# A change to a kernel

A Trainium2 kernel in Tile. Each change is traced through the code before it is run; then its result is given, and at the end why.

## The inputs

From the reference program:

~~~python
kernel_name = 'mk_gnn_resnorm_d1_gnn_r8_91c47e'
~~~

The reference program's inputs, by name, type and shape:

~~~text
x: float32 [6250, 128]
src: int32 [106250]
dst: int32 [106250]
edge_attr_64: float32 [106250, 64]
edge_weight: float32 [106250]
node_vec: float32 [6250]
L0_gnn_time_w: float32 [32]
L0_gnn_time_b: float32 [32]
L0_gnn_Wq1: float32 [128, 128]
L0_gnn_bq1: float32 [128]
L0_gnn_Wk1: float32 [128, 128]
L0_gnn_bk1: float32 [128]
L0_gnn_Wv1: float32 [128, 128]
L0_gnn_bv1: float32 [128]
L0_gnn_We1: float32 [96, 128]
L0_gnn_Ws1: float32 [128, 128]
L0_gnn_bs1: float32 [128]
L0_gnn_Wq2: float32 [128, 128]
L0_gnn_bq2: float32 [128]
L0_gnn_Wk2: float32 [128, 128]
L0_gnn_bk2: float32 [128]
L0_gnn_Wv2: float32 [128, 128]
L0_gnn_bv2: float32 [128]
L0_gnn_We2: float32 [96, 128]
L0_gnn_Ws2: float32 [128, 128]
L0_gnn_bs2: float32 [128]
L0_gnn_bn_g: float32 [128]
L0_gnn_bn_b: float32 [128]
~~~

## The kernel

This version passes the check below. Parts that the changes do not touch are left out, as marked.

~~~python
from contextlib import ExitStack
import concourse.bass as bass
import concourse.tile as tile
from concourse import mybir
from concourse._compat import with_exitstack
F32 = mybir.dt.float32
I32 = mybir.dt.int32
AF = mybir.ActivationFunctionType
OP = mybir.AluOpType
AX = mybir.AxisListType
P = 128
D = 128
H = 2
C = D // H
MSG = 64
TD = 32
ED = TD + MSG
# ... lines 18 to 34 left out
T = 8
CE = T * P
NN = P // H
NQ = 4
GN = NN // NQ
GH = P // NQ
QE = CE // NQ
NC = 104
NG = NQ * NC
EW = ED + 1
BITS = 8
PAD = 1 << 13
EC = ED + 2 * BITS
FW = 1 + D + EC
APART = 2.0 ** 120
# ... lines 50 to 55 stand in the diff
            time_w, time_b, conv1, conv2, bn_g, bn_b, out):
    nc = tc.nc
    N = x.shape[0]
    E = src.shape[0]
    NB = -(-N // P)
    NP = NB * P
    NF = N // P
    NR = N - NF * P
    EP = next(p for p in range(P, 0, -1) if E % p == 0)
    EC = E // EP
    G = E // GE + NB
    const = ctx.enter_context(tc.tile_pool(name="const", bufs=1))
    dram = ctx.enter_context(tc.tile_pool(name="dram", bufs=1, space=bass.MemoryType.DRAM))
# ... lines 69 to 80 left out
    before = const.tile([P, P], F32, name="before")
    nc.vector.tensor_scalar(before, jp, 0.0, None, op0=OP.is_gt)
# ... lines 83 to 87 left out
    nc.vector.tensor_scalar(row1, row, 1.0, None, op0=OP.add)
    def bcast(name, ap, n):
        t = const.tile([P, n], F32, name=name)
        nc.sync.dma_start(t, bass.AP(tensor=ap.tensor, offset=ap.offset, ap=[[0, P], [1, n]]))
# ... lines 92 to 96 left out
    order = ctx.enter_context(ExitStack())
    op = order.enter_context(tc.tile_pool(name="order", bufs=1))
# ... lines 99 to 115 left out
    for c, w in ((1, conv1), (2, conv2)):
# ... lines 117 to 120 left out
        for i, m in enumerate("kvs"):
            nc.sync.dma_start(wkvs[:, i, :], w["W" + m])
            b = w["b" + m]
            nc.sync.dma_start(bkvs[:, i, :], bass.AP(tensor=b.tensor, offset=b.offset, ap=[[0, P], [1, D]]))
# ... lines 125 to 128 left out
        nc.vector.tensor_scalar(bqs, bq, 1.0 / C ** 0.5, None, op0=OP.mult)
        wt[c] = (wq, bqs, wkvs, bkvs, we)
    tw = bcast("tw", time_w, TD)
    tb = bcast("tb", time_b, TD)
# ... lines 133 to 149 left out
    nc.vector.tensor_scalar(lo1, lo_i, 1.0, None, op0=OP.add)
    srcf = op.tile([EP, EC], F32, name="srcf")
    nc.vector.tensor_copy(srcf, srci)
    with tc.tile_pool(name="ow", bufs=2) as ow, tc.tile_pool(name="ops", bufs=1, space=bass.MemoryType.PSUM) as ops:
        per = op.tile([EP, NB], F32, name="per")
        for b in range(NB):
            oh = ow.tile([EP, EC], F32, name="oh")
            nc.vector.tensor_scalar(oh, hi, float(b), None, op0=OP.is_equal, op1=OP.add, accum_out=per[:, b:b + 1])
# ... lines 158 to 162 left out
        nc.vector.tensor_scalar(ng_i, tot, float(GE - 1), None, op0=OP.add)
# ... lines 164 to 168 left out
        nc.vector.tensor_tensor_scan(sgi, ones[:, :NB], ng, 0.0, OP.mult, OP.add)
# ... lines 170 to 172 left out
        nc.vector.scalar_tensor_tensor(off, sg[:EP], float(GE), pre, op0=OP.mult, op1=OP.add)
# ... lines 174 to 177 left out
        for b in range(NB):
            nc.vector.scalar_tensor_tensor(blk, gi, sg[:, b:b + 1], blk, op0=OP.is_ge, op1=OP.add)
        rows = const.tile([P, G], I32, name="rows")
        nc.vector.tensor_scalar(rows, blk, float(P), row, op0=OP.mult, op1=OP.add)
        same = const.tile([P, G], F32, name="same")
# ... lines 183 to 185 left out
        nc.vector.tensor_scalar(fresh, same, 1.0, -LOWEST, op0=OP.subtract, op1=OP.mult)
        posf = op.tile([EP, EC], F32, name="posf")
        nc.vector.memset(posf, -1.0)
        for b in range(NB):
# ... lines 190 to 192 left out
            nc.vector.tensor_tensor_scan(run, ones[:EP, 0:1].to_broadcast([EP, EC]), oh, off[:, b:b + 1],
                                         OP.mult, OP.add)
# ... lines 195 to 218 left out
    with tc.tile_pool(name="pw", bufs=2) as pw, tc.tile_pool(name="pps", bufs=2, space=bass.MemoryType.PSUM) as pps:
# ... lines 220 to 229 left out
    with tc.tile_pool(name="rw", bufs=3) as rwp:
        for j0 in range(0, EC, ecols):
# ... lines 232 to 237 left out
            for j in range(ecols):
                s = nc.gpsimd.indirect_dma_start(
                    out=rec_d, out_offset=bass.IndirectOffsetOnAxis(ap=pos[:, j0 + j:j0 + j + 1], axis=0),
# ... lines 241 to 246 left out
    def encode(r, kv, work):
        def t3(name):
            return work.tile([P, GT, TD], F32, name=name)
        shape = [P, GT, TD]
# ... lines 251 to 256 left out
        nc.vector.tensor_scalar(k, arg, INV_2PI, ROUND, op0=OP.mult, op1=OP.add)
        nc.vector.tensor_scalar(k, k, ROUND, None, op0=OP.subtract)
        for part in (PI_A, PI_B, PI_C):
            nc.vector.scalar_tensor_tensor(arg, k, -part, arg, op0=OP.mult, op1=OP.add)
# ... lines 261 to 263 left out
        nc.vector.tensor_scalar(h, z, COS[-1], None, op0=OP.mult)
        for a in COS[-2:0:-1]:
            nc.vector.scalar_tensor_tensor(h, h, a, z, op0=OP.add, op1=OP.mult)
        nc.scalar.activation(r[:, :, :TD], h, AF.Copy, bias=COS[0])
    def conv(c, kv_d, qt_d, agg_d):
        we = wt[c][4]
        w = 2 * D + (c == 1)
        with ExitStack() as cs:
            load = cs.enter_context(tc.tile_pool(name=f"load{c}", bufs=3))
            work = cs.enter_context(tc.tile_pool(name=f"work{c}", bufs=3))
            state = cs.enter_context(tc.tile_pool(name=f"state{c}", bufs=2))
            p_tr = cs.enter_context(tc.tile_pool(name=f"p_tr{c}", bufs=3, space=bass.MemoryType.PSUM))
            p_s = cs.enter_context(tc.tile_pool(name=f"p_s{c}", bufs=2, space=bass.MemoryType.PSUM))
            p_pt = cs.enter_context(tc.tile_pool(name=f"p_pt{c}", bufs=2, space=bass.MemoryType.PSUM))
            p_av = cs.enter_context(tc.tile_pool(name=f"p_av{c}", bufs=1, space=bass.MemoryType.PSUM))
            m = state.tile([P, H], F32, name="m")
            nc.vector.memset(m, LOWEST)
            den = state.tile([P, H], F32, name="den")
            nc.vector.memset(den, 0.0)
            acc = state.tile([P, H, C], F32, name="acc")
            nc.vector.memset(acc, 0.0)
            def front(g):
                rowsg = rows[:, g:g + 1]
                eat = load.tile([ED, GE], F32, name="eat")
                if c == 1:
                    r = load.tile([P, GT, TD + RW], F32, name="r")
                    nc.sync.dma_start(r[:, :, TD:], rec_d[g * GE:(g + 1) * GE, :].rearrange("(t p) d -> p t d", p=P))
# ... lines 291 to 294 left out
                qt = load.tile([P, P], F32, name="qt")
                nc.gpsimd.indirect_dma_start(out=qt, out_offset=None, in_=qt_d,
                                             in_offset=bass.IndirectOffsetOnAxis(ap=rowsg, axis=0))
                kv = load.tile([P, GT, w], F32, name="kv")
                for t in range(GT):
                    nc.gpsimd.indirect_dma_start(out=kv[:, t, :], out_offset=None, in_=kv_d,
                                                 in_offset=bass.IndirectOffsetOnAxis(ap=srcs[:, g, t:t + 1], axis=0))
# ... lines 302 to 323 left out
                nc.vector.tensor_scalar(mask, pd, row1, MASKED, op0=OP.not_equal, op1=OP.mult)
                return qt, kve, kt, mask
            def back(g, qt, kve, kt, mask):
                nonlocal m, den, acc
                rowsg = rows[:, g:g + 1]
                s = work.tile([P, H, GE], F32, name="s")
                top = work.tile([P, H], F32, name="top")
                for h in range(H):
                    ps = p_s.tile([P, GE], F32, name="ps")
                    nc.tensor.matmul(ps, qt[h * C:(h + 1) * C, :], kt[h * C:(h + 1) * C, :], start=True, stop=True)
                    nc.vector.tensor_tensor_reduce(s[:, h, :], ps, mask, 1.0, MASKED, OP.add, OP.max,
                                                   top[:, h:h + 1])
                mp = work.tile([P, H], F32, name="mp")
                nc.vector.tensor_scalar(mp, m, same[:, g:g + 1], fresh[:, g:g + 1], op0=OP.mult, op1=OP.add)
# ... lines 338 to 348 left out
                for h in range(H):
                    nc.scalar.activation(s[:, h, :], s[:, h, :], AF.Exp, bias=neg[:, h:h + 1],
                                         accum_out=sums[:, h:h + 1])
# ... lines 352 to 360 left out
                den = state.tile([P, H], F32, name="den")
# ... lines 362 to 364 left out
                acc = state.tile([P, H, C], F32, name="acc")
                nc.vector.tensor_mul(acc, old, keep[:, :, None].to_broadcast([P, H, C]))
                nc.vector.tensor_add(acc, acc, pv)
                inv = work.tile([P, H], F32, name="inv")
                nc.vector.tensor_scalar(inv, den, 1e-30, None, op0=OP.max)
                nc.vector.reciprocal(inv, inv)
                res = work.tile([P, D], F32, name="res")
                nc.vector.tensor_mul(res.rearrange("p (h c) -> p h c", h=H), acc,
                                     inv[:, :, None].to_broadcast([P, H, C]))
                nc.gpsimd.indirect_dma_start(out=agg_d, out_offset=bass.IndirectOffsetOnAxis(ap=rowsg, axis=0),
                                             in_=res, in_offset=None)
# ... lines 376 to 380 left out
    with ExitStack() as bs:
        one = bs.enter_context(tc.tile_pool(name="bn1", bufs=1))
        pw = bs.enter_context(tc.tile_pool(name="bnw", bufs=2))
        pps = bs.enter_context(tc.tile_pool(name="bnp", bufs=2, space=bass.MemoryType.PSUM))
# ... lines 385 to 395 left out
        nc.vector.tensor_reduce(mu, hT[:, :N], AX.X, OP.add)
        nc.vector.tensor_scalar(mu, mu, 1.0 / N, None, op0=OP.mult)
# ... lines 398 to 400 left out
        nc.scalar.activation(sq, hT[:, :N], AF.Square, accum_out=var)
        nc.vector.tensor_scalar(var, var, 1.0 / N, EPS, op0=OP.mult, op1=OP.add)
# ... lines 403 to 413 left out
    with tc.tile_pool(name="ln", bufs=2) as ln:
        nb = 7
        for b0 in range(0, NB, nb):
# ... lines 417 to 422 left out
            mean = ln.tile([P, nb], F32, name="mean")[:, :n]
            nc.vector.tensor_reduce(mean, y, AX.X, OP.add)
            nc.vector.tensor_scalar(mean, mean, 1.0 / D, None, op0=OP.mult)
            nc.vector.tensor_sub(y, y, mean[:, :, None].to_broadcast(shape))
# ... lines 427 to 429 left out
            nc.vector.tensor_reduce(var, sq, AX.X, OP.add)
            nc.vector.tensor_scalar(var, var, 1.0 / D, EPS, op0=OP.mult, op1=OP.add)
# ... lines 432 to 441 left out
def load_features(nc, pl, x, node_vec):
    N = x.shape[0]
# ... lines 444 to 463 left out
def room(nc, pl, const, c, w, brief=None):
    wq, wk = ((brief or const).tile([P, D], F32, name=f"{name}{c}") for name in ("fwq", "fwk"))
    web, ws = (const.tile([P, D], F32, name=f"{name}{c}") for name in ("fwe", "fws"))
    bq, bk = (const.tile([P, 1], F32, name=f"{name}{c}") for name in ("fbq", "fbk"))
    nc.gpsimd.memset(web[:32], 0.0)
    pl.raw[c] = (wq, wk, web, bq, bk)
    pl.web[c] = web
    pl.ws[c] = ws
    return ((wq, w["Wq"]), (wk, w["Wk"]), (web[P - EW:P - 1], w["We"]), (bq, w["bq"].rearrange("(p a) -> p a", a=1)),
            (bk, w["bk"].rearrange("(p a) -> p a", a=1)), (web[P - 1:], w["bv"].rearrange("(a d) -> a d", a=1)),
# ... lines 474 to 478 left out
def broadcast(nc, const, name, ap, n):
    t = const.tile([P, n], F32, name=name)
    nc.sync.dma_start(t, bass.AP(tensor=ap.tensor, offset=ap.offset, ap=[[0, P], [1, n]]))
# ... lines 482 to 492 left out
def matrices(nc, pl, c, const, bank, brief=None):
    wq, wk, web, bq, bk = pl.raw[c]
    turned = []
    for i, w in enumerate((wq, wk, web)):
        pt = bank()
# ... lines 498 to 508 left out
    for i, kt in enumerate((wkt, wett)):
        for h in range(H):
            r = slice(h * C, (h + 1) * C)
            pm = bank()
# ... lines 513 to 515 left out
            pb = bank()
            nc.tensor.matmul(pb[:, 0:1], kt[r, :], bq[r, :], start=True, stop=True)
            b = const.tile([P, 1], F32, name=f"fb{c}{h}{i}")
            nc.vector.tensor_scalar(b, pb[:, 0:1], -1.0 / C ** 0.5, None, op0=OP.mult)
# ... lines 520 to 523 left out
def codes(nc, pl, const, mw, bank):
# ... lines 525 to 528 left out
    nc.vector.tensor_scalar(cn[:, ED:ED + BITS], bits, 0.0, APART, op0=OP.not_equal, op1=OP.mult)
    nc.vector.tensor_scalar(cn[:, ED + BITS:EC], bits, 0.0, APART, op0=OP.is_equal, op1=OP.mult)
    pt = bank()
# ... lines 532 to 534 left out
def tables(nc, pl, c, fT, b0, work, bank):
    o = work.tile([P, GE, H, 2], F32, name="fo", tag="fo", bufs=1)
    for i, (a, b) in enumerate(pl.mats[c]):
        pg = bank()
        pl.step = nc.tensor.matmul(pg, a, fT, start=True, stop=True)
        if i == 2 * H:
# ... lines 541 to 543 left out
        elif i < H:
            nc.scalar.activation(o[:, :, i, 0], pg, AF.Identity, bias=b)
        else:
            nc.vector.scalar_tensor_tensor(
                o[:, :, i - H, 1].rearrange("p (b n) -> p b n", n=P), pg.rearrange("p (b n) -> p b n", n=P), b,
                pl.code[:, None, :].to_broadcast([P, GE // P, P]), op0=OP.add, op1=OP.add)
        if i == 2 * H - 1:
# ... lines 551 to 569 left out
def ordered(ctx: ExitStack, tc: tile.TileContext, pl, x, dst, edge_attr_64, conv2, bn_g, bn_b, out):
    nc = tc.nc
    N = x.shape[0]
# ... lines 573 to 575 left out
    ident, wv, web, tw, tb = pl.ident, pl.wv, pl.web, pl.tw, pl.tb
    const = ctx.enter_context(tc.tile_pool(name="fconst", bufs=1))
    dram = ctx.enter_context(tc.tile_pool(name="fdram", bufs=1, space=bass.MemoryType.DRAM))
    h_d = dram.tile([N + NN, D], F32, name="h_d")
    hn_d = dram.tile([N, D], F32, name="hn_d")
    at_round = [0]
    stats = const.tile([P, -(-N // GE), 6], F32, name="fstats")
    res_d = dram.tile([NP, D], F32, name="res_d")
    enc_d = dram.tile([NC, P, T * TD], F32, name="enc_d")
    et_d = dram.tile([NC, EC, CE], F32, name="et_d")
    xT = pl.xT = const.tile([P, NP], F32, name="fxT")
    def bounds(j):
        return max(0, N - GN * (NG - j)), min(N - GN if j % NQ else N - NN, GN * j)
# ... lines 589 to 597 left out
    def targets():
# ... lines 599 to 601 left out
        for i in range(1, NQ):
            nc.vector.tensor_scalar(lane[:, 2:3], lane[:, 0:1], GH * i - 0.5, -float(GH), op0=OP.is_gt, op1=OP.mult)
# ... lines 604 to 611 left out
        pg = pl.bank().rearrange("p (i c) -> p i c", c=P)
# ... lines 613 to 616 left out
        nc.vector.tensor_scalar(none, pg[:, 1, :NC], float(H), own, op0=OP.mult, op1=OP.is_le)
        nc.vector.tensor_scalar(target, pg[:, 0, :NC], float(H), own, op0=OP.mult, op1=OP.add)
        nc.vector.scalar_tensor_tensor(target, none, float(P), target, op0=OP.mult, op1=OP.add)
    AHEAD = 4
    SINGLE, LATE = 43, 85
    def encoded(j):
        return j - 3 if SINGLE <= j < LATE else j - 2
    RAW = 6
    hidden = list(range(-(-N // GE)))
    def conv(c, extra, first_blocks=None):
        cs = ExitStack()
        load = cs.enter_context(tc.tile_pool(name=f"fload{c}", bufs=6 if c else AHEAD + 3))
        work = cs.enter_context(tc.tile_pool(name=f"fwork{c}", bufs=2))
        small = cs.enter_context(tc.tile_pool(name=f"fsmall{c}", bufs=3))
# ... lines 631 to 638 stand in the diff
        outgoing = []
        def send(n=1):
            for _ in range(min(n, len(outgoing))):
                to, rows = outgoing.pop(0)
                nc.sync.dma_start(to, rows)
        groups = [slice(g * GH, (g + 1) * GH) for g in range(NQ)]
        norm = [None, None, None]
        done = []
        def fetch(k):
            s = ch[k] = Plan()
            s.behind = ch.get(k - 1)
            if c:
                send()
            s.nb = []
            for j in range(NQ * k, NQ * k + NQ):
# ... lines 654 to 660 stand in the diff
            else:
                e0 = k * CE + whole * P
                nc.vector.memset(f[:, whole:], 0.0)
                nc.sync.dma_start(f[:, :whole, attr], edge_attr_64[k * CE:e0, :].rearrange("(t p) d -> p t d", p=P))
                nc.sync.dma_start(f[:E - e0, whole, attr], edge_attr_64[e0:, :])
            if c:
                nc.vector.memset(f[:, :, D + EW:1 + D + EW], 1.0)
            else:
                bits = small.tile([P, T, BITS], I32, name="fbits")
                nc.vector.tensor_tensor(bits, pl.dsts[:, :, k:k + 1].to_broadcast([P, T, BITS]),
                                        pl.bitm[:, None, :].to_broadcast([P, T, BITS]), OP.bitwise_and)
                nc.vector.tensor_scalar(f[:, :, D + EW:D + EW + BITS], bits, 0.0, None, op0=OP.is_equal)
                nc.vector.tensor_scalar(f[:, :, D + EW + BITS:], bits, float(NN), None, op0=OP.min)
            s.tab = load.tile([P, NN * H, 2], F32, name="ftab")
            for g, r in enumerate(groups):
                nc.sync.dma_start(s.tab[:, r], pl.tab_d[c][:, bass.ds(s.nb[g], GN)].rearrange("p n h w -> p (n h) w"))
            if c == 0:
                s.skip = load.tile([P, NN], F32, name="fsk", bufs=AHEAD + 4)
                nc.sync.dma_start(s.skip, pl.skip_d[:, bass.ds(s.nb[0], NN)])
            if c:
                s.z = load.tile([P, T, TD], F32, name="fz", bufs=AHEAD)
# ... lines 682 to 688 stand in the diff
            f = ch[k].f
            for t in rows:
                if k == NC - 1 and t > whole:
                    continue
                row = nc.gpsimd.indirect_dma_start(
                    out=f[:, t, (1 if c else 0):1 + D], out_offset=None, in_=(h_d[:N, :] if k < RAW else hn_d) if c else pl.xv_d,
                    in_offset=bass.IndirectOffsetOnAxis(ap=pl.srcs[:, t, k:k + 1], axis=0))
                if behind is not None:
                    tc.add_manual_dep(row.ins, behind.ins.name, together, reason="the row gathers of a chunk keep TensorE's pace")
                    behind = None
        shape = [P, T, TD]
        def lead(k):
            return 3 if c else AHEAD
        def yield_first(bring):
            if not c:
                bring(range(T))
                return
            bring(range(5))
            bring(range(5, T), pl.step)
            first_blocks()
        def hide(n):
            step = None
            for b0 in hidden[:n]:
                step = put_rows(hn_d, b0, *turned_rows(b0, small.tile([P, GE // P, P], F32, name="fhn", bufs=4)))
            del hidden[:n]
            return step
        args, turned = [], []
        def encode(k):
            s = ch[k]
            if not args:
                args.append(work.tile([P, 2, T, TD], F32, name="farg"))
            arg = args[0][:, len(args) - 1]
            args.append(k)
            rel = work.tile([P, T], F32, name="frel")
# ... lines 723 to 726 left out
            nc.vector.tensor_scalar(turn, arg, INV_2PI, 0.25, op0=OP.mult, op1=OP.add)
            nc.vector.tensor_scalar(turn, turn, ROUND, ROUND, op0=OP.add, op1=OP.subtract)
            for part in (PI_A, PI_B, PI_C):
                nc.vector.scalar_tensor_tensor(arg, turn, -part, arg, op0=OP.mult, op1=OP.add)
            nc.vector.tensor_scalar(arg, arg, -3 * HALF_PI, HALF_PI, op0=OP.max, op1=OP.min)
        def sine():
            arg, *of = args
            args.clear()
            z = work.tile([P, 2, T, TD], F32, name="fzs")
            nc.scalar.activation(z[:, :len(of)], arg[:, :len(of)], AF.Sin, bias=qpi)
            turned.extend((k, z[:, i]) for i, k in enumerate(of))
        def place():
            for k, z in turned:
                nc.vector.tensor_copy(ch[k].f[:, :, 1 + D:1 + D + TD], z)
                nc.sync.dma_start(enc_d[k].rearrange("p (t d) -> p t d", d=TD), z)
            turned.clear()
        def turn_in(k, u):
            s = ch[k]
            if u == 0:
                s.ft = work.tile([P, CE], F32, name="fft")
                if c == 0:
                    s.et = work.tile([EC, CE], F32, name="fet")
            px = p_tr.tile([P, GE], F32, name="fpx", tag="tr")
            for t in range(4):
                last = nc.tensor.transpose(px[:, t * P:(t + 1) * P], s.f[:, u * 4 + t, 1:1 + D], ident)
            if c and k < RAW:
                nc.scalar.activation(s.ft[:, u * GE:(u + 1) * GE], px, AF.Relu, bias=pl.shift, scale=pl.scale)
            else:
                nc.scalar.copy(s.ft[:, u * GE:(u + 1) * GE], px)
            if c:
                return last
            pe = p_tr.tile([P, GE], F32, name="fpe", tag="tr")
            for t in range(4):
                last = nc.tensor.transpose(pe[:EC, t * P:(t + 1) * P], s.f[:, u * 4 + t, 1 + D:], ident)
            nc.scalar.copy(s.et[:, u * GE:(u + 1) * GE], pe[:EC])
            if u:
                nc.sync.dma_start(et_d[k], s.et)
            return last
        def score(k):
            s = ch[k]
            n = len(window(k, 0)) * P
            s.ps = p_s.tile([P, GE], F32, name="fps")[:, :n]
            todo = []
            for g, r in enumerate(groups):
                tiles, at = window(k, g), 0
                for own in (False, True):
                    part = [t for t in tiles if (t >= 0) == own]
                    for i in range(2 if part else 0):
                        todo.append((at, g, r, s if own else s.behind, i, tiles.index(part[0]) * P, part[0] % T * P, len(part) * P))
                        at += len(part) * P
            steps = []
            for _, _, r, of, i, to, at, n in sorted(todo, key=lambda one: one[:2]):
                kd = EC if i else D
                steps.append(nc.tensor.matmul(s.ps[r, to:to + n], s.tab[:kd, r, i], (of.et if i else of.ft)[:kd, at:at + n],
                                              start=i == 0, stop=i == 1))
            half, step = steps[NQ - 1], steps[-1]
            return half, step
        def lowest(k):
            s = ch[k]
            low = small.tile([P, 1], F32, name="flow")
            nc.vector.tensor_reduce(low, s.ps, AX.X, OP.min)
            s.bias = small.tile([P, 1], F32, name="fm")
            nc.vector.tensor_scalar(s.bias, low, HIGHEST, None, op0=OP.min)
        def weigh(k):
            s = ch[k]
            s.s = work.tile([P, GE], F32, name="fs")
            nc.scalar.activation(s.s[:, :s.ps.shape[1]], s.ps, AF.Exp, bias=s.bias, scale=-1.0)
        def turn_weights(k):
            s = ch[k]
            s.pt = work.tile([P, GE], F32, name="fpt")
            n = len(window(k, 0))
            pp = p_tr.tile([P, GE], F32, name="fppt", tag="tr")
            for t in range(n):
                last = nc.tensor.transpose(pp[:, t * P:(t + 1) * P], s.s[:, t * P:(t + 1) * P], ident)
            nc.scalar.copy(s.pt[:, :n * P], pp[:, :n * P])
            return last
        def gather_sums(k):
# ... lines 804 to 810 stand in the diff
            for t in range(n):
                for g, r in enumerate(groups):
                    i = tiles[g][t]
                    f = (s if i >= 0 else s.behind).f
                    steps.append(nc.tensor.matmul(s.pa[r], s.pt[:, t * P + g * GH:t * P + (g + 1) * GH],
                                                  f[:, i % T, 1:1 + D + EW], start=t == 0, stop=t == n - 1))
            return steps[3], steps[7], steps[-1]
        def divide(k):
            s = ch[k]
            inv = small.tile([P, 1], F32, name="finv")
            nc.vector.tensor_scalar(inv, s.pa[:, D + ED:], 1e-30, None, op0=OP.max)
            nc.vector.reciprocal(inv, inv)
            s.a = small.tile([P, D + EW], F32, name="fa", bufs=2)
            nc.vector.tensor_scalar(s.a, s.pa, inv, None, op0=OP.mult)
            s.sel = small.tile([P, P], F32, name="fsel", bufs=2)
            nc.vector.tensor_scalar(s.sel, place_of, target[:, k:k + 1], None, op0=OP.is_equal)
        def normalise(k):
            rows = ch[k].f[:, :, 1:1 + D]
            for i, op in enumerate((OP.mult, OP.add)):
                nc.vector.tensor_tensor(rows, rows, pl.spread[:, None, i].to_broadcast([P, T, D]), op)
            nc.vector.tensor_scalar(rows, rows, 0.0, None, op0=OP.max)
        def finish_turn(k):
            s = ch[k]
            nc.tensor.matmul(s.po[:, 0], s.a[:, :D], s.sel, start=True, stop=True)
            step = nc.tensor.matmul(s.po[:, 1], s.a[:, EW:], s.sel, start=True, stop=True)
            s.at = small.tile([P, 2, P], F32, name="fat", bufs=2)
# ... lines 837 to 861 stand in the diff
                if k == NC - 1:
                    send(len(outgoing))
                    nc.sync.dma_start(hT[:, N - NN:N], res)
                else:
                    outgoing.append((hT[:, bass.ds(s.nb[0], NN)], res))
                    send()
                if k == NC - 1:
                    pr = pl.bank()[:NN, :P]
                    nc.tensor.transpose(pr, res, ident)
                    rows = small.tile([NN, P], F32, name="fhl", bufs=1)
                    nc.vector.tensor_copy(rows, pr)
                    nc.sync.dma_start(h_d[N - NN:N, :], rows)
                return
            k0 = max(i for i in STARTS if i <= k)
            g = k - k0
            n = next(i for i in (*STARTS, NC) if i > k) - k0
            if g == 0:
                norm[:] = [lnp.tile([NN, LG, D], F32, name="fy"), lnp.tile([NN, LG], F32, name="fvar"), []]
            y, var, where = norm
# ... lines 881 to 887 stand in the diff
            nc.scalar.activation(sq, y[:, g], AF.Square, accum_out=var[:, g:g + 1])
            if g == n - 1:
                nc.vector.tensor_scalar(var[:, :n], var[:, :n], 1.0 / D, EPS, op0=OP.mult, op1=OP.add)
                nc.scalar.activation(var[:, :n], var[:, :n], AF.Sqrt)
                if k < NC - 2:
                    spare = small.tile([1, 1], F32, name="fspare", bufs=2)
                    nc.scalar.activation(spare, pl.ones[0:1, 0:1], AF.Exp)
                nc.vector.reciprocal(var[:, :n], var[:, :n])
                for i, at_ in enumerate(where):
                    done.append((k0 + i, at_, y[:, i], var[:, i:i + 1]))
        def store(j, at, rows, scale):
            o = small.tile([NN, D], F32, name="fout", bufs=6)
            nc.scalar.activation(o, rows, AF.Copy, scale=scale)
            if j == NC - 1:
                outgoing.append((out[N - NN:N, :], o))
                return
            outgoing.append((out[bass.ds(at, NN), :], o))
# ... lines 905 to 915 stand in the diff
                    for j in coming:
                        gather(j, rows, behind)
                for j in coming:
                    fetch(j)
                if not c:
                    send()
                elif not coming:
                    send(2)
                if k == -lead(-NC):
                    yield_first(bring)
                elif k < -1 and c:
                    for t in range(0, T, 2):
                        bring((t, t + 1), hide(1) if t else None)
                elif k < -1:
                    bring(range(T))
                elif not filling:
                    bring(range(1), ended)
# ... lines 933 to 939 stand in the diff
                    bring((2,), step)
                place()
                if on(k - 2):
                    divide(k - 2)
                if c == 0 and k == NC + 1:
                    at_round[0] = k
# ... lines 946 to 952 stand in the diff
                if on(k - 2):
                    step = finish_turn(k - 2)
                if k >= -1 and not filling:
                    bring((3,), step)
                step = turn_in(k + 1, 0) if on(k + 1) else None
                if k >= -1:
                    bring(range(5) if filling else (4,), step)
                if on(k):
                    weigh(k)
                step = turn_in(k + 1, 1) if on(k + 1) else None
# ... lines 963 to 966 left out
                for j in (k + 2, k + 3):
                    if c == 0 and on(j) and encoded(j) == k:
                        encode(j)
                        if not SINGLE <= j < LATE:
                            sine()
                if k >= 0:
                    at_round[0] = k
                    if c and hidden:
                        hide(4 if k == 0 else 3)
                    else:
# ... lines 977 to 990 stand in the diff
                if k >= -1:
                    for t, step in zip((6, 7), steps):
# ... lines 993 to 1000 stand in the diff
                    send(len(outgoing))
                score(last - 1)
                turn_weights(last - 2)
                divide(last - 3)
                lowest(last - 1)
                weigh(last - 1)
                finish_turn(last - 3)
                turn_in(last, 0)
                attributes(last - 1)
                finish(last - 3)
                put()
                gather_sums(last - 2)
                turn_weights(last - 1)
                divide(last - 2)
                finish_turn(last - 2)
                attributes(last)
                gather_sums(last - 1)
                finish(last - 2)
                put()
                turn_in(last, 1)
                score(last)
                divide(last - 1)
                finish_turn(last - 1)
                lowest(last)
                weigh(last)
                turn_weights(last)
                finish(last - 1)
                put()
                gather_sums(last)
                divide(last)
                finish_turn(last)
                finish(last)
            at_round[0] = 2 * NC
            for _ in extra:
                pass
            for rows in done:
                store(*rows)
            send(len(outgoing))
    NT = NP // GE
    with tc.tile_pool(name="fpw", bufs=2) as pw:
        with tc.tile_pool(name="ftp", bufs=3, space=bass.MemoryType.PSUM) as mp, tc.manual_schedule():
# ... lines 1042 to 1050 left out
        def turned_rows(b0, rows=None):
            r0 = b0 * GE
            n = -(-min(GE, N - r0) // P)
            pt = pl.bank().rearrange("p (b d) -> p b d", d=P)
# ... lines 1055 to 1071 left out
        def rest():
            def second():
                yield from load_others(nc, pl, const, conv2, bn_g, bn_b)
                yield from matrices(nc, pl, 1, const, lambda: pl.bank()[:, :P])
# ... lines 1076 to 1078 left out
            for b0 in range(1, NT):
                yield from tables(nc, pl, 0, xT[:, b0 * GE:(b0 + 1) * GE], b0, pw, lambda: pl.bank())
# ... lines 1081 to 1086 left out
            for b0, k in enumerate(needs):
                while at_round[0] < 3 + k:
# ... lines 1089 to 1094 left out
            while at_round[0] < 2 * NC:
# ... lines 1096 to 1103 left out
        nc.vector.tensor_scalar(std, moments[:, 1:], EPS, None, op0=OP.add)
# ... lines 1105 to 1111 left out
        def residual(b0):
# ... lines 1113 to 1122 left out
            pg = pl.bank().rearrange("p (b d) -> p b d", d=D)
# ... lines 1124 to 1128 left out
        def block(b0):
            res = residual(b0)
            next(res)
            yield from tables(nc, pl, 1, hT[:, b0 * GE:(b0 + 1) * GE], b0, pw, lambda: pl.bank())
            next(res, None)
# ... lines 1134 to 1140 left out
        with tc.tile_pool(name="fpp2", bufs=3, space=bass.MemoryType.PSUM) as pp, tc.manual_schedule():
            pl.bank = lambda: pp.tile([P, GE], F32, name="fpg")
# ... lines 1143 to 1148 left out
            for i, col in enumerate((scale, shift)):
                nc.vector.tensor_scalar(diag[:, i], ident, col, None, op0=OP.mult)
# ... lines 1151 to 1159 left out
def tile_gnn_resnorm(ctx: ExitStack, tc: tile.TileContext, x, src, dst, edge_attr_64, edge_weight, node_vec,
                     time_w, time_b, conv1, conv2, bn_g, bn_b, out):
    nc = tc.nc
    N = x.shape[0]
    E = src.shape[0]
    keep = ctx.enter_context(tc.tile_pool(name="keep", bufs=1))
    made = ctx.enter_context(tc.tile_pool(name="made", bufs=1, space=bass.MemoryType.DRAM))
# ... lines 1167 to 1169 left out
    with tc.tile_pool(name="plan", bufs=1) as pl, tc.tile_pool(name="planw", bufs=2) as mw, \
            tc.tile_pool(name="planp", bufs=2, space=bass.MemoryType.PSUM) as pp, tc.manual_schedule():
        left = E - (NC - 1) * CE
        NP = got.NP = -(-(N + NN) // GE) * GE
# ... lines 1174 to 1178 left out
        got.raw, got.web, got.ws, got.mats = {}, {}, {}, ([], [])
        got.tab_d = [made.tile([P, NP, H, 2], F32, name=f"tab{c}_d") for c in (0, 1)]
# ... lines 1181 to 1187 left out
        def rows(eng, to, flat, n, parts=((0, 96), (96, NC - 1)), end=None):
            for r0, r1 in parts:
                eng.dma_start(to[r0:r1], bass.AP(tensor=flat.tensor, offset=flat.offset + r0 * CE, ap=[[CE, r1 - r0], [1, n]]))
# ... lines 1191 to 1197 left out
        for i, at in enumerate((-3 * P - 1, P)):
            nc.scalar.dma_start(tail[:, i, :NQ - i], bass.AP(tensor=dst.tensor, offset=dst.offset + (NC - 1) * CE + at,
# ... lines 1200 to 1204 left out
        got.wv = [keep.tile([P, D], F32, name=f"fwv{c}") for c in (0, 1)]
        got.later = [*room(nc, got, keep, 1, conv2), (got.wv[1], conv2["Wv"])]
# ... lines 1207 to 1223 left out
        def bank():
# ... lines 1225 to 1227 left out
        srcs = got.srcs = keep.tile([P, T, NC], I32, name="fsrcs")
        ew = got.ew = keep.tile([P, T, NC], F32, name="few")
        dsts = got.dsts = keep.tile([P, T, NC], I32, name="fdsts")
        def columns(t, to):
# ... lines 1232 to 1235 left out
            for t0 in range(0, T, 4):
# ... lines 1237 to 1248 left out
        py = pp.tile([1, NQ, P], F32, name="ppick2", bufs=1)
# ... lines 1250 to 1260 left out
        at = starts.rearrange("a c i -> a (c i)")
# ... lines 1262 to 1265 left out
        nc.vector.tensor_tensor_scan(nbf[:, 1:first], most[:, 1:first], at[:, 1:first], 0.0, OP.add, OP.min)
        for i in range(NQ + 1):
            nc.vector.memset(nbf[:, first + i:first + i + 1], float(N - NN + GN * i))
# ... lines 1269 to 1271 left out
        nc.vector.scalar_tensor_tensor(most[:, :first], ahead[:, :first], 0.0, nbf[:, :first], op0=OP.add, op1=OP.is_ge,
                                       accum_out=edge[:, 0:1])
        nc.vector.tensor_sub(most, at[:, 2:NG + 2], ahead)
        nc.vector.tensor_scalar(most, most, float(P) - 0.5, 0.0, op0=OP.is_gt, op1=OP.add, accum_out=edge[:, 1:2])
# ... lines 1276 to 1279 left out
        nc.vector.scalar_tensor_tensor(most[:, 0:NQ], ends[:, 0], 0.0, nbf[:, first:NG], op0=OP.add, op1=OP.is_ge,
                                       accum_out=edge[:, 3:4])
        nc.vector.scalar_tensor_tensor(most[:, 0:NQ - 1], ends[:, 1, :NQ - 1], 0.0, nbf[:, first + 1:NG], op0=OP.add,
                                       op1=OP.is_lt, accum_out=edge[:, 4:5])
        for i, (of, limit, op) in enumerate(((nbf[:, first - 1:first], N - NN - GN - 0.5, OP.is_lt),
                                             (nbf[:, first - NQ:first - NQ + 1], N - NN + 0.5, OP.is_gt),
                                             (nbf[:, first - 1:first], N - GN + 0.5, OP.is_gt),
                                             (at[:, first:first + 1], N - NN - 0.5, OP.is_lt))):
# ... lines 1288 to 1349 left out
~~~

## The check

Each version is built for the chip and then run in the instruction-level simulator with its race detector on. The run must end, and the outputs must be finite and agree with the reference within bounds. A version can fail by a data race, a semaphore race, a deadlock, NaN or inf, wrong values, a read of memory that it has not written, or a refusal by the build. The simulator fills memory that was never written with NaN and refuses most reads of bytes that still belong to an earlier tile. Tile gives a tile its slot at its first write; tiles of one tag take their slots in the order in which the code first writes them, while other ready work may be reordered; a deadlock over slots is found when the kernel is built.

## Change 1, to the kernel above

~~~diff
--- before.py
+++ after.py
@@ -50,6 +50,7 @@
 HIGHEST = 2.0 ** 119
 LG = 2
 SWITCH = NC - 3
+STEADY = NC - 8
 STARTS = (*range(0, NC - 2, LG), NC - 2, NC - 1)
 @with_exitstack
 def general(ctx: ExitStack, tc: tile.TileContext, x, src, dst, edge_attr_64, edge_weight, node_vec,
@@ -631,8 +632,10 @@
         lnp = cs.enter_context(tc.tile_pool(name="fln", bufs=2)) if c else None
         p_tr = cs.enter_context(tc.tile_pool(name=f"fp_tr{c}", bufs=4, space=bass.MemoryType.PSUM))
         p_s = cs.enter_context(tc.tile_pool(name=f"fp_s{c}", bufs=2, space=bass.MemoryType.PSUM))
-        p_a = cs.enter_context(tc.tile_pool(name=f"fp_a{c}", bufs=2, space=bass.MemoryType.PSUM))
+        p_a = cs.enter_context(tc.tile_pool(name=f"fp_a{c}", bufs=1 if c else 2, space=bass.MemoryType.PSUM))
+        p_o = cs.enter_context(tc.tile_pool(name="fp_o", bufs=1, space=bass.MemoryType.PSUM)) if c else None
         pl.bank = lambda: p_tr.tile([P, GE], F32, name="fpg", tag="tr")
+        joined = p_o.tile([P, 4, P], F32, name="fpo") if c else None
         together = mybir.DependencyInfo(mybir.DependencyClass.Sync, mybir.DependencyReason.DATA)
         ets = [pl.xT[:EC, i * CE:(i + 1) * CE] for i in range(AHEAD + 2)]
         ch = {}
@@ -654,7 +657,7 @@
                 lo, hi = bounds(j)
                 s.nb.append(lo if lo == hi else N - GN * (NG - j) if j >= NG - NQ else
                             nc.sync.value_load(pl.nbs[0:1, j:j + 1], min_val=lo, max_val=hi))
-            s.f = f = load.tile([P, T, FW], F32, name="ff")
+            s.f = f = load.tile([P, T, FW], F32, name="ff", bufs=AHEAD + 3)
             attr = slice(1 + D + TD, D + EW)
             if k < NC - 1:
                 nc.sync.dma_start(f[:, :, attr], edge_attr_64[k * CE:(k + 1) * CE, :].rearrange("(t p) d -> p t d", p=P))
@@ -682,7 +685,7 @@
                 nc.sync.dma_start(s.z, enc_d[k].rearrange("p (t d) -> p t d", d=TD))
                 s.et = ets[k % len(ets)]
                 nc.sync.dma_start(s.et, et_d[k])
-                s.r = load.tile([NN, D], F32, name="fr", bufs=7)
+                s.r = load.tile([NN, D], F32, name="fr", bufs=9)
                 nc.sync.dma_start(s.r, res_d[bass.ds(s.nb[0], NN), :])
                 send()
         def gather(k, rows, behind=None):
@@ -804,7 +807,8 @@
             s = ch[k]
             bank = p_a.tile([P, 2, 2 * P], F32, name="fpa")
             s.pa = bank[:, 0, :D + EW]
-            s.po = bank[:, 1].rearrange("p (i n) -> p i n", i=2)
+            s.po = joined[:, :2] if c else bank[:, 1].rearrange("p (i n) -> p i n", i=2)
+            s.product = joined[:NN, 2] if c else s.po[:, 0]
             tiles = [window(k, g) for g in range(NQ)]
             n = len(tiles[0])
             steps = []
@@ -837,25 +841,24 @@
             nc.vector.tensor_copy(s.at, s.po)
             return step
         def product(k):
-            po, at = ch[k].po, ch[k].at
+            at = ch[k].at
             if c == 0:
-                nc.tensor.matmul(po[:, 0], wv[c], at[:, 0], start=True, stop=False)
-                nc.tensor.matmul(po[:, 0], web[c], at[:, 1], start=False, stop=True)
+                nc.tensor.matmul(ch[k].product, wv[c], at[:, 0], start=True, stop=False)
+                nc.tensor.matmul(ch[k].product, web[c], at[:, 1], start=False, stop=True)
                 return
             at = at.rearrange("p i (n h) -> p i n h", h=H)
             for h in range(H):
                 r = slice(h * C, (h + 1) * C)
-                nc.tensor.matmul(po[:NN, 0, r], at[:, 0, :, h], wv[c][:, r], start=True, stop=False)
-                nc.tensor.matmul(po[:NN, 0, r], at[:, 1, :, h], web[c][:, r], start=False, stop=True)
+                nc.tensor.matmul(ch[k].product[:, r], at[:, 0, :, h], wv[c][:, r], start=True, stop=False)
+                nc.tensor.matmul(ch[k].product[:, r], at[:, 1, :, h], web[c][:, r], start=False, stop=True)
         def finish(k):
             product(k)
             complete(k)
         def complete(k):
             s = ch.pop(k)
-            po = s.po
             if c == 0:
                 res = small.tile([P, NN], F32, name="fres")
-                heads = po[:, 0].rearrange("p (n h) -> p n h", h=H)
+                heads = s.product.rearrange("p (n h) -> p n h", h=H)
                 for h in range(H):
                     r = slice(h * C, (h + 1) * C)
                     nc.vector.tensor_add(res[r], heads[r, :, h], s.skip[r])
@@ -881,7 +884,7 @@
             where.append(s.nb[0])
             res = small.tile([NN, D], F32, name="fres")
             mean = small.tile([NN, 1], F32, name="fmean")
-            nc.vector.scalar_tensor_tensor(res, po[:NN, 0], 1.0, s.r, op0=OP.mult, op1=OP.add, accum_out=mean)
+            nc.vector.scalar_tensor_tensor(res, s.product, 1.0, s.r, op0=OP.mult, op1=OP.add, accum_out=mean)
             nc.vector.tensor_scalar(mean, mean, -1.0 / D, None, op0=OP.mult)
             nc.vector.tensor_scalar(y[:, g], res, mean, None, op0=OP.add)
             sq = small.tile([NN, D], F32, name="fsq")
@@ -905,11 +908,62 @@
         def pull(gen, n):
             for _ in range(n):
                 next(gen, None)
+        def attributes(k):
+            nc.vector.tensor_copy(ch[k].f[:, :, 1 + D:1 + D + TD], ch[k].z)
+        def steady(k, held):
+            def on(j):
+                return 0 <= j < NC
+            fetch(k + lead(k))
+            gather(k + lead(k), range(T), held)
+            if on(k - 1):
+                lowest(k - 1)
+            if on(k - 3):
+                divide(k - 3)
+            if on(k - 1):
+                weigh(k - 1)
+            if on(k - 5):
+                complete(k - 5)
+            if on(k - 2):
+                gather_sums(k - 2)
+            score(k)
+            if on(k - 4):
+                product(k - 4)
+            at_round[0] = k
+            if hidden:
+                hide(4 if k == 0 else 3)
+            else:
+                pull(extra, (3 if k == 3 else 2) if k < 6 else 1)
+            if on(k - 1):
+                turn_weights(k - 1)
+            if on(k - 3):
+                finish_turn(k - 3)
+            turn_in(k + 1, 0)
+            held = turn_in(k + 1, 1)
+            if k < RAW:
+                normalise(k)
+            attributes(k)
+            if done:
+                store(*done.pop(0))
+            return held
+        def catch_up(k):
+            lowest(k)
+            weigh(k)
+            complete(k - 4)
+            finish(k - 3)
+            divide(k - 2)
+            finish_turn(k - 2)
+            finish(k - 2)
+            gather_sums(k - 1)
         with cs, tc.manual_schedule():
-            ended = None
+            ended = held = None
             for k in range(-lead(-NC), NC - 2 if c else NC + 3):
                 def on(j):
                     return 0 <= j < NC
+                if c and 0 <= k <= STEADY:
+                    held = steady(k, held)
+                    if k == STEADY:
+                        catch_up(k)
+                    continue
                 coming = [j for j in range(k + lead(k - 1), k + lead(k) + 1) if on(j)]
                 filling = c and k == -1
                 def bring(rows, behind=None):
@@ -933,7 +987,7 @@
                 half, scored = score(k) if on(k) else (None, None)
                 if k >= -1 and not filling:
                     bring((1,), half)
-                if on(k - 3) and k <= SWITCH:
+                if not c and on(k - 3) and k <= SWITCH:
                     product(k - 3)
                 step = turn_weights(k - 1) if on(k - 1) else None
                 if k >= -1 and not filling:
@@ -946,7 +1000,7 @@
                     pull(extra, 2)
                 if on(k):
                     lowest(k)
-                if on(k - 3) and k <= SWITCH:
+                if not c and on(k - 3) and k <= SWITCH:
                     complete(k - 3)
                 elif not c:
                     send()
@@ -977,14 +1031,14 @@
                         pull(extra, (3 if k == 3 else 2) if c and k < 6 else 2 if k < 4 or k > 96 else 1)
                 if len(args) == 3:
                     sine()
-                if on(k - 2) and k >= SWITCH:
+                if on(k - 2) and (c or k >= SWITCH):
                     finish(k - 2)
                 elif not c:
                     send()
                 if c and on(k):
                     if k < RAW:
                         normalise(k)
-                    nc.vector.tensor_copy(ch[k].f[:, :, 1 + D:1 + D + TD], ch[k].z)
+                    attributes(k)
                 for _ in range(min(len(done), 2 if k > NC - 6 else 1)):
                     store(*done.pop(0))
                 *steps, ended = gather_sums(k - 1) if on(k - 1) else (None, None, None)
@@ -993,8 +1047,6 @@
                         bring((t,), step)
             if c:
                 last = NC - 1
-                def attributes(k):
-                    nc.vector.tensor_copy(ch[k].f[:, :, 1 + D:1 + D + TD], ch[k].z)
                 def put():
                     while done:
                         store(*done.pop(0))
~~~

### Trace

**1. The hunks, in order.**
- `STEADY = NC - 8` = 96, a new Python constant.
- For c=1, `p_a` goes from 2 banks to 1, and a pool `fp_o` with one bank is added. `joined` is a [128,4,128] F32 tile, 2048 bytes per partition.
- `ff` gets bufs 7 (c=1 had 6), and `fr` goes from 7 to 9.
- `s.po` and the new `s.product` become views of `joined` for c=1; for c=0, `s.product` is `s.po[:, 0]`.
- `product` and `complete` use `s.product`.
- New functions `attributes`, `steady` and `catch_up`. For c=1 the loop takes `steady` for k = 0..96, and `catch_up(96)` runs once.
- The old path for c=1 no longer runs product/complete at k-3; it runs `finish(k - 2)` always.
- The local `attributes` of the tail is removed.

**2. PSUM banks.** c=1 holds p_tr 4 + p_s 2 + p_a 1 + p_o 1 = 8; before it was 4+2+2 = 8. `fpa` is 2·256·4 = 2048 bytes, one bank. c=0 is unchanged. The total fits.

**3. SBUF.** `ff` is 8·241·4 = 7712 bytes, so c=1 grows by 7712 + 2·512 = 8736 bytes. The c=0 round also holds seven `ff`, and beside them `fet`, `farg` and `fzs` (8192 + 4096 + 4096), which c=1 lacks. The full total cannot be formed from the printed lines, and nothing printed points to an overflow.

**4. Can `joined` lose data between chunks?** In trip k, PE runs `product(k - 4)` into `joined[:NN, 2]`, then `finish_turn(k - 3)` into columns 0 and 1. The PSUM page of the Trainium skill says that a starting matmul clears the written bits over bank × quadrants, not the data. Each group here is finished before the next begins: the h=0 pair, the h=1 pair, then two single matmuls. The cleared bits therefore cost nothing. `complete(k - 5)` reads column 2 earlier in trip k, before `product(k - 4)` overwrites it. At k=5, `product(0)` ran in trip 4, `complete(0)` runs in trip 5, then `product(1)`. PE writes and VectorE reads of this one tile are ordered by Tile's dependency tracking. Sound.

**5. One `fpa` slot.** `divide(k - 3)` reads `s.pa` before `gather_sums(k - 2)` writes the next one. At the handover, `gather_sums(94)` follows `divide(93)`, and `divide(94)` precedes `gather_sums(95)`. In trip 97, `divide(95)` precedes `gather_sums(96)`. In the tail, `divide(last - 2)` precedes `gather_sums(last - 1)`. No wait on a later reader.

**6. `ff`, `fr`, `fz`, `ftab`.**
- Trip k first writes chunk k+3. Chunk k-3 is still read by `gather_sums(k - 2)` as behind, so k-3..k+3 are live: 7, the bound given.
- For `fr`, k-5..k+3 are live: 9, the bound given.
- `fz` holds k..k+3: 4. `attributes(k - 1)` ran in trip k-1.
- `ftab` holds 4 of 6.
- `ets[(k+3)%6]` replaces chunk k-3, last read by `score(k - 2)`.

**7. The work tiles.** `fft`: `turn_in(k + 1, 0)` takes the slot of k-1, last read by `score(k)` just before. `fps`: `weigh(k - 1)` precedes `score(k)`. `fat`: `product(k - 4)` precedes `finish_turn(k - 3)`. Banks with tag `tr` between two pulls: one from `turn_weights`, two from `turn_in`, as in the old order.

**8. Values at the start.** Trips -3..-1 fetch chunks 0, 1, 2; `steady(0)` fetches 3. `turn_in(0)` runs at k=-1, and `normalise(0)` runs after it and before `gather_sums(0)` in trip 2. Chunk 6 is gathered from `hn_d` in trip 3; the hides of trips 0, 1 and 2 (4, 3, 3) come before it, as formerly. The pull counts agree for k ≤ 96.

**9. Does the handover leave each chunk in the right state?** After `steady(96)`: complete up to 91, product 92, finish_turn 93, gather_sums 94, weights turned 95, score 96. `catch_up(96)` adds lowest/weigh 96, `complete(92)`, `finish(93)`, divide/finish_turn/`finish(94)`, `gather_sums(95)`. Trip 97 then needs `turn_weights(96)`, `divide(95)` and `finish(95)`. No chunk is missed or done twice. Numerically right, but three completes now run back to back.

**10. What slots do three completes take?** `norm[:] = [lnp.tile(... "fy"), lnp.tile(... "fvar"), []]` runs when g == 0, from a pool with `bufs=2`. Groups are pairs (88,89), (90,91), (92,93), (94,95). The tiles stay in use through `done` until `store` reads `y[:, i]` and `var[:, i:i + 1]` on ScalarE.
- Trip 94: `complete(89)` puts 88 and 89 into `done`; 88 is stored.
- Trip 95: `complete(90)` takes a new `fy`; 89 is stored.
- Trip 96: `complete(91)` puts in 90 and 91; `store(*done.pop(0))` stores only 90. `done` = [91].

Slots now: pair 88 free, pair 90 held by the outstanding store of 91.

**11. Inside `catch_up(96)`.** `complete(92)`: k0 = 92, g = 0, takes the slot of pair 88. `complete(93)`: g = 1, `done` = [91, 92, 93]. `complete(94)`: k0 = 94, g = 0, asks for a third `fy`. Both slots are held: pair 90 by the store of 91, pair 92 by the stores of 92 and 93. No line of `catch_up` calls `store` or `put`. The next store stands near the end of trip 97.

**12. Can the store slip ahead?** The first write of the new tile is `nc.vector.tensor_scalar(y[:, g], res, mean, ...)`. It needs pair 90's release, so the ScalarE copy in `store` of 91. Ahead of that copy on ScalarE, in code order, stands `nc.scalar.activation(sq, y[:, g], AF.Square, ...)` of chunk 94, which reads the blocked write. The PSUM page calls ScalarE's queue strict FIFO. The loop is under `tc.manual_schedule()`, which by its name keeps the code's order; its implementation is not printed. Kept in order, this is a closed cycle: VectorE write, ScalarE store, ScalarE Square, VectorE write. Only free reordering of the store would undo it.

**13. Remaining places.** In the tail each `finish` is followed by `put()`, which empties `done` before the next group, so no such shortage arises there. `held` is a transpose from the previous trip, so the manual dependency points backwards. Each `fout` goes into `outgoing`, which `fetch` sends from twice per trip.

**14. Weighing.** Banks, `joined`, `fpa`, `ff` and `fr` all close with exact counts. The fault is the third `fy`/`fvar` pair at `complete(94)` with `store` of 91 still to come. It does not depend on data, and it would be met when slots are assigned at build, before any values exist. The forecast is a deadlock over slots; the remaining doubt is whether the manual schedule allows the store to move up.

Verdict before the run: it deadlocks (chance of passing: 8 in 100).

### Result

The version deadlocked.

~~~text
DeadlockException: Deadlock detected!
Tile fy_33715 (needed by I-33721, InstTensorScalarPtr from kernel.py::889) is waiting for a slot of tag 'fy' (without tag= or offset=, a tile's tag is its name) of pool 'fln' (bufs=2); all of that tag's slots are held by fy_33453, fy_33675.
If the tiles on a line above must be live at the same time, raise bufs= for their tag or give some of them another tag.
  line 1400, in kernel: nc, given = launch_program(inputs)
  line 1393, in launch_program: with tile.TileContext(nc) as tc:
~~~

## Trying a fix

Steps 10 to 12 found this: `fy_33715` is the tile of pair (94, 95), and `fy_33453` and `fy_33675` hold both `bufs=2` slots of `fln` for pairs 90 and 92. The repair must store chunks 91, 92 and 93 before `finish(k - 2)` in `catch_up`.

~~~diff
--- before.py
+++ after.py
@@ -953,4 +953,6 @@
             divide(k - 2)
             finish_turn(k - 2)
+            while done:
+                store(*done.pop(0))
             finish(k - 2)
             gather_sums(k - 1)
~~~

All three stores now precede chunk 94's first write. A single store would only delay the shortage to `finish(96)`. Trip 97 then stores 94 and trip 98 stores 95, while chunk 96 takes the free slot. With chunk 90's rows, `outgoing` reaches four `fout` tiles of six, and `fetch(100)` sends two. The printed banks and load slots also close at the handover. The remaining risk is a fault in left-out lines that the build stop hid. Chance of passing: 86 in 100.

The patched version passed the check.

The run confirms that the slots suffice in code order and that no second fault shows in the check; the patched version was not run on a chip. The patch cures the fault and keeps the change, giving up only the later place of three stores. "must store chunks 91, 92 and 93" is too strong: by the same count, storing 91 and 92 there would do. No other printed place needs mending.

## Why change 1 failed

A tile gets its slot at its first write, as printed under the check, and a slot returns only after the last use of the tile that held it. The message reports a first write that waits for such a return. The original kernel had no `catch_up`: its loop completed one chunk per trip, two only in trip 101 (`k == SWITCH`), and reached the store loop in each trip.

On a chip. The build stops while the instructions are being ordered, so no program exists and nothing reaches a chip.

The trace in hindsight. The forecast was right, and steps 10 and 11 decided it. Step 13 is slightly wrong in saying that each `finish` of the tail is followed by `put()`: the last one, `finish(last)`, is not, and `for rows in done: store(*rows)` stores what is left in `done` after it, which does no harm since no further group follows. Step 12 rested partly on a guess, since it read `tc.manual_schedule()` "by its name"; the result settles that doubt, as the store was not moved up to free a slot. Step 3 left the SBUF total open for want of printed lines, and the patched version, which leaves `ff` and `fr` as the change set them, settles that the space suffices.

To carry over. When a change adds a handover that completes several chunks at once, count the tiles still waiting in a deferred list such as `done` against the pool's `bufs`, and, where the code's order is kept as under the manual schedule here, check that the reads that free a slot stand in the code before the write that needs it.
